# A change to a kernel

A Trainium2 kernel in raw Bass. Each change is traced through the code before it is run; then its result is given, and at the end why.

## The inputs

From the reference program:

~~~python
kernel_name = 'mk_adaln_ffn_d2_seqx_r8_7d9d22'
~~~

The reference program's inputs, by name, type and shape:

~~~text
x: float32 [64, 32, 512]
itok_B_0_7: int32 [64]
itok_B_2182_4065: int32 [64]
itok_B_6_15: int32 [64]
_lenS: int32 [64]
L0_cond_W_sess: float32 [8, 32, 64]
L0_cond_b_sess: float32 [8, 64]
L0_cond_W2: float32 [64, 32]
L0_cond_b2: float32 [32]
L0_ffn_qweight: int32 [64, 512]
L0_ffn_qzeros: int32 [4, 64]
L0_ffn_scales: float16 [4, 512]
L0_ffn_bias: float16 [512]
L1_cond_base_weight: float32 [512, 512]
L1_cond_base_bias: float32 [512]
L1_cond_lora_A_w: float32 [32, 16, 512]
L1_cond_lora_B_w: float32 [32, 512, 16]
L1_ffn_W: float32 [512, 512]
L1_ffn_b: float32 [512]
L1_ffn_A: float32 [512, 32]
L1_ffn_Bmat: float32 [32, 512]
L1_ffn_LiMEs: float32 [8, 32]
~~~

## The kernel

This version passes the check below. Parts that the changes do not touch are left out, as marked.

~~~python
from contextlib import ExitStack
import concourse.bass as bass
from concourse import mybir
F32 = mybir.dt.float32
F32R = mybir.dt.float32r
F16 = mybir.dt.float16
I32 = mybir.dt.int32
ALU = mybir.AluOpType
ACT = mybir.ActivationFunctionType
AX = mybir.AxisListType
P = 128
def adaln_ffn_program(nc, x, sess_ids, seq_lens, lora_ids, chan_counts, W_sess, b_sess, W2, b2,
                      qweight, qzeros, scales, bias16_in, Wb, bb, lora_A, lora_B, W, b, A, Bmat, LiMEs, out):
    NB, C, D = x.shape
    NT = NB * C // P
    BT = P // C
    NS, _, HID = W_sess.shape
    NA, RK, _ = lora_A.shape
    KC = D // P
    R32, NE = A.shape[1], LiMEs.shape[0]
    RH = BT * RK
    NZ = 2 * NE + R32
    ZW = 64
# ... lines 24 to 32 left out
    with ExitStack() as ctx:
        def sb(name, shape, dt):
            return ctx.enter_context(nc.sbuf_tensor(name, shape, dt))
        def sem(name):
            return ctx.enter_context(nc.semaphore(name))
        x_all = sb("x_all", [P, NT, D], F32)
# ... lines 39 to 43 left out
        az = sb("az", [P, 2, 2 * BT, KC, 2, RK], F32R)
        gel = sb("gel", [P, 2, D], F32)
        wide = sb("wide", [P, D], F32)
        W16 = sb("W16", [P, KC, D], F16)
        c16 = sb("c16", [P, D], F16)
        cT16 = sb("cT16", [P, D], F16)
# ... lines 50 to 62 left out
        ident = sb("ident", [P, P], F32)
# ... lines 64 to 82 left out
        ones2 = sb("ones2", [2, P], F32)
        bb_raw = sb("bb_raw", [P, KC], F32)
        bz = sb("bz", [P, NE], F32)
        small = sb("small", [P, 16], F32)
        oddp = sb("oddp", [P, 1], F32)
        lrow = sb("lrow", [P, R32], F32)
        rowsel = sb("rowsel", [P, 2], F32)
        W_raw = [x_all[:, 12 + 2 * i:14 + 2 * i, :] for i in range(2)]
        Wb_raw = x_all[:, 8:12, :]
        lB_raw = [x_all[:, 4 + m, :].rearrange("p (a j r) -> p a j r", j=KC, r=RK) for m in range(KC)]
        lA_raw = x_all[:, 12:16, :]
# ... lines 94 to 96 left out
        lBs = xT_part(4, 2 * KC * D).rearrange("p (s j n) -> p s j n", s=2, j=KC)
        staged = xT_part(8, 6 * D).rearrange("p (i n) -> p i n", i=6)
        L_st = staged[:, 0:4, :].rearrange("p (m s) n -> p m s n", m=2)
        Lz_st = staged[:, 4, :].rearrange("p (m s w) -> p m s w", m=KC, s=2)
        f32r_row = staged[:, 5, :]
# ... lines 102 to 113 stand in the diff
        b_raw = W16_raw[0:NS, 2 * KC * R32:2 * KC * R32 + HID]
        bm_raw, crow = wide[:, :], wide[:, :]
        zall_flat = zall[:, :, :].rearrange("p t c -> p (t c)")
        sel_terms = zall_flat[:, 0:4 * NB].rearrange("p (i t j) -> p i t j", i=4, j=BT)
        fAT = zall_flat[0:R32, 4 * NB:4 * NB + D].rearrange("r (j p) -> r j p", j=KC)
        z_T = zall_flat[0:ZW, 0:D]
        L_rows = WT[:, :, :, :].rearrange("p s k d -> p (s k d)").rearrange("p (u h d) -> p u h d", u=NW, h=2)
        zp = Wbs[:, 0, :, :].rearrange("p k d -> p (k d)").rearrange("p (t a r) -> p t a r", t=NT, r=R32).bitcast(F32)
        zT = Wbs[:, 1, :, :].rearrange("p k d -> p (k d)").rearrange("p (t c) -> p t c", t=NT)
        BD = gel[:, 0, :]
        zw = gel[:, 1, :].rearrange("p (t r) -> p t r", t=NT)
        rt = W16_raw.rearrange("p (i n) -> p i n", n=NT * NE)
        ps = [ctx.enter_context(nc.psum_tensor(f"ps{i}", [P, D], F32)) for i in range(3)]
        ps_ct = ctx.enter_context(nc.psum_tensor("ps_ct", [P, 2 * D], F16))
        ps += [ps_ct[:, :].bitcast(F32)]
# ... lines 129 to 137 stand in the diff
                     "crow_in", "bz_in", "Bm", "lrow", "x0", "x1", "x2", "x3", "x4"] + [f"lB{m}" for m in range(KC)]
# ... lines 139 to 146 stand in the diff
        s_Gp, s_Ghi, s_Glo = sem("G_psum"), sem("G_hi"), sem("G_lo")
        s_Lp, s_Lhi, s_Llo = sem("L_psum"), sem("L_hi"), sem("L_lo")
# ... lines 149 to 155 stand in the diff
        s_wg = [sem(f"wsel_in{u}") for u in range(NW)]
        s_lzd = [sem("lz_in0"), sem("lz_in1")]
        s_Lr = [sem(f"L_rows_in{u}") for u in range(NW)]
        s_az = [sem("az_in0"), sem("az_in1")]
        s_gate, s_wbd = sem("gather_gate"), sem("wbd_ready")
        s_hid, s_gelu, s_cond, s_mask, s_c16, s_ctp, s_cT, s_ffn, s_f16, s_b16, s_x1, s_xTp, s_hi, s_lo = (
            sem(n) for n in ("hid_psum", "gelu_done", "cond_psum", "tmask", "c16_ready", "ct_psum", "cT_ready",
                             "ffn_psum", "f16_ready", "f16_biased", "x1_ready", "x1T_psum", "x1T_hi", "x1T_lo"))
        s_hz, s_zlo, s_zsum, s_hm, s_hTp, s_hThi, s_hTlo, s_l48, s_zc = (
            sem(n) for n in ("hz_psum", "hz_lo_copied", "hz_summed", "h_masked", "hT_psum", "hT_hi", "hT_lo", "z_psum", "z_ready"))
        s_main, s_evac = sem("main_psum"), sem("main_added")
        s_rp, s_ra, s_rv = sem("routing_psum"), sem("routing_act"), sem("routing_dve")
        s_zones, s_zph, s_zs, s_zTp, s_zTs = (sem(n) for n in ("zp_ones", "zp_hi", "zp_split", "zT_psum", "zT_ready"))
        s_zmm, s_fin, s_out = sem("delta_psum"), sem("out_ready"), sem("out_stored")
# ... lines 170 to 177 left out
        def in_group(t):
            return "x0" if t < 2 else "x1" if t < 4 else f"x{t // 4 + 1}"
        @block.sync
        def _(sp):
            def load_x(name, a, b):
                sp.dma_start(x_all[:, a:b, :], x_rows[a * P:b * P, :].rearrange("(a p) t -> p a t", p=P)).then_inc(dma[name], 16)
            for i, ids in ((0, sess_ids), (3, chan_counts)):
                sp.dma_start(ids_i[0:1, i, :], row(ids)).then_inc(dma["ids"], 16)
            for i in range(2):
                sp.dma_start(W_raw[i], W[2 * i * P:2 * (i + 1) * P, :].rearrange("(m p) o -> p m o", p=P)).then_inc(dma[f"W{i}"], 16)
            for i in range(2):
                sp.dma_start(Wb_raw[:, 2 * i:2 * i + 2, :],
                             Wb.rearrange("(p j) d -> p j d", j=KC)[:, 2 * i:2 * i + 2, :]).then_inc(dma[f"Wb{i}"], 16)
# ... lines 191 to 218 stand in the diff
                             L_st[:, m % 2, :, :].bitcast(F32)).then_inc(s_L_st[m % 2], 16)
            store_L(0)
            sp.wait_ge(s_Lz, 1)
            sp.dma_start(L_z_dram.rearrange("(m p) w -> p m w", p=P),
                         Lz_st.rearrange("p m s w -> p m (s w)").bitcast(F32)).then_inc(s_Lz_st, 16)
            def fetch_az(t):
                if t >= 2:
                    sp.wait_ge(s_hz, t - 1)
                for j in range(BT):
                    a = sp.value_load(ids_i[0:1, 2, BT * t + j:BT * t + j + 1], min_val=0, max_val=NA - 1)
                    sp.dma_start(az[:, t % 2, j:j + 1].rearrange("p j k s r -> p j (k s r)").bitcast(F32),
                                 AT[:, bass.ds(a, 1)].rearrange("p a k s r -> p a (k s r)").bitcast(F32)).then_inc(s_az[t % 2], 16)
            sp.wait_ge(s_Alo, KC)
            fetch_az(0)
            load_x("x4", 12, 16)
            store_L(1)
            sp.wait_ge(s_Bm_split, 1)
            sp.dma_start(crow, row(b).to_broadcast([P, D])).then_inc(dma["crow_in"], 16)
# ... lines 237 to 241 left out
            for t in FINISH:
                sp.wait_ge(s_fin, finished[t])
                sp.dma_start(out_rows[t * P:(t + 1) * P, :], x_all[:, t, :]).then_inc(s_out, 16)
            for m in range(2):
                sp.wait_ge(s_L_st[m], 16 * KC // 2)
            sp.wait_ge(s_out, 16 * NT)
        @block.gpsimd
        def _(pool):
            count = [0]
            def link(ins):
                count[0] += 1
                ins.then_inc(s_pool, 1)
                pool.wait_ge(s_pool, count[0])
# ... lines 255 to 259 left out
            nc.gpsimd.memset(ones2[:, :], 1.0).then_inc(s_const, 1)
            link(nc.gpsimd.memset(ident[:, :], 0.0))
            nc.gpsimd.affine_select(out=ident[:, :], in_=ident[:, :], compare_op=ALU.not_equal, fill=1.0, base=0,
                                    pattern=[[-1, P]], channel_multiplier=1).then_inc(s_const, 1)
# ... lines 264 to 268 left out
            pool.sem_inc(s_masks, 1)
            link(nc.gpsimd.memset(W2bd[:, :, :], 0.0))
            pool.sem_inc(s_masks, 1)
# ... lines 272 to 283 left out
            def make_wbd(t):
# ... lines 285 to 287 left out
                nc.gpsimd.tensor_tensor(
                    wbd[:, t % 2, :, :], wsel[:, t % NW, :].unsqueeze(1).to_broadcast([P, 2, HID]),
                    mch[:, t, :].unsqueeze(2).to_broadcast([P, 2, HID]), ALU.mult).then_inc(s_wbd, 1)
# ... lines 291 to 305 left out
            pool.wait_ge(s_ids, 1)
# ... lines 307 to 311 left out
            pool.sem_inc(s_masks, 1)
            band(rowsel[:, :], [[-1, 2]], 1, base=-3 * R32)
            pool.sem_inc(s_masks, 1)
# ... lines 315 to 330 left out
            pool.sem_inc(s_masks, 1)
            nc.gpsimd.memset(zp[:, :, 3, 2:R32], 0.0).then_inc(s_zones, 1)
# ... lines 333 to 336 left out
        def _(act):
            def copy(dst, src):
                return nc.scalar.activation(dst, src, ACT.Copy)
# ... lines 340 to 344 left out
            act.wait_ge(s_masks, 2)
            for h in range(2):
# ... lines 347 to 357 stand in the diff
                     lB_raw[m].rearrange("p a j r -> p j a r")).then_inc(s_lBhi, 1)
            def L_hi(m):
                act.wait_ge(s_Lp, m + 1)
                if m >= 2:
                    act.wait_ge(s_L_st[m % 2], 16)
                copy(L_st[:, m % 2, 0, :], L_bank[m][:, :]).then_inc(s_Lhi, 1)
            def A_hi(k):
                act.wait_ge(s_Ap, k + 1)
                copy(AT[:, :, k, 0, :], A_bank[k][:, :].rearrange("p (a r) -> p a r", r=RK)).then_inc(s_Ahi, 1)
            def gelu(t):
# ... lines 368 to 374 stand in the diff
                    nc.scalar.activation(gel[:, p, :], ps_hid[p][:, :], ACT.Gelu,
                                         bias=bsess[:, 2 * t + p:2 * t + p + 1]).then_inc(s_gelu, 1)
            def f_copy(t):
                act.wait_ge(s_ffn, t + 1)
                if t == 0:
                    act.wait_ge(s_deq, 1)
                else:
                    act.wait_ge(s_x1, t)
                copy(f16[:, :], ps_f[:, :]).then_inc(s_f16, 1)
            def z_lo(t):
                act.wait_ge(s_hz, t + 1)
                if t > 0:
                    act.wait_ge(s_hTp, t)
                copy(zlo, ps_z[:, P:2 * P]).then_inc(s_zlo, 1)
            def hT_hi(t):
                act.wait_ge(s_hTp, t + 1)
                copy(xT_all[:, t, NX - 1, :], ps_z[:, 2 * P:3 * P]).then_inc(s_hThi, 1)
            def x_hi(t):
                act.wait_ge(s_xTp, t + 1)
                if t == 4:
                    act.wait_ge(s_Lp, KC)
                    act.wait_ge(s_Lzp, 1)
                if t == 8:
                    for m in range(2):
                        act.wait_ge(s_L_st[m], 16 * KC // 2)
                    act.wait_ge(s_Lz_st, 16)
# ... lines 401 to 434 stand in the diff
            nc.scalar.activation(rt[:, 3, :], rt[:, 4, :], ACT.Exp, scale=-2.0).then_inc(s_ra, 1)
            for q in range(4):
                act.wait_ge(s_zTp, q + 1)
                copy(zT[:, 4 * q:4 * q + 4, :].rearrange("p t c -> p (t c)"), ps[5 + q % 2][:, :]).then_inc(s_zTs, 1)
        @block.vector
        def _(dve):
            count = [0]
            def link(ins):
                count[0] += 1
                ins.then_inc(s_chain, 1)
                dve.wait_ge(s_chain, count[0])
            def tt(o, a, bb_, op):
                return nc.vector.tensor_tensor(o, a, bb_, op)
            def ts_(o, a, s1, s2, op0, op1=None):
                return nc.vector.tensor_scalar(o, a, s1, s2, op0, op1) if op1 is not None else \
                    nc.vector.tensor_scalar(o, a, s1, None, op0)
# ... lines 451 to 455 left out
            nc.vector.tensor_copy(ids_row, ids_i[0:1, :, :].rearrange("p i n -> p (i n)")).then_inc(s_row, 1)
            dve.wait_ge(s_masks, 1)
            nc.vector.tensor_copy(ident16[:, :], ident[:, :]).then_inc(s_const, 1)
# ... lines 459 to 462 left out
            link(ts_(q_shift[:, 0:1], pid_i[:, 3:4], 4, None, ALU.logical_shift_left))
            link(nc.vector.tensor_copy(oddp[:, :], pid_f[:, 3:4]))
            link(tt(m2[:, :], m32[:, 0:2], m32[:, 2:4], ALU.add))
            link(nc.vector.tensor_copy(m4[:, :, :], m32[:, :].unsqueeze(1).to_broadcast([P, 4, BT])))
            link(tt(m4[:, 2, :], m16[:, 0, :], m16[:, 1, :], ALU.add))
            dve.wait_ge(s_idp, 1)
            link(tt(sel_terms, ids_f.rearrange("p i (t j) -> p i t j", j=BT),
                    m4[:, :, :].unsqueeze(2).to_broadcast([P, 4, NT, BT]), ALU.mult))
            link(nc.vector.tensor_reduce(sel[:, 0:4, :], sel_terms, AX.X, ALU.add))
            link(ts_(sel[:, 4, :], sel[:, 0, :], float(C), pid_f[:, 1:2], ALU.mult, ALU.add))
            link(nc.vector.tensor_copy(idx_w[:, :], sel[:, 4, :]))
            link(ts_(sel[:, 4, :], sel[:, 2, :], float(RK), pid_f[:, 2:3], ALU.mult, ALU.add))
            link(nc.vector.tensor_copy(idx_l[:, :], sel[:, 4, :]))
            link(ts_(sel[:, 4, :], sel[:, 3, :], pid_f[:, 1:2], None, ALU.is_gt))
# ... lines 477 to 490 stand in the diff
                nc.vector.memset(Rz[:, part, :, NZ:ZW].bitcast(F32), 0.0)
            link(nc.vector.tensor_copy(Rz[:, 0, :, 2 * NE:NZ], fA[:, :, :]))
            link(lo_of(Rz[:, 1, :, 2 * NE:NZ], fA[:, :, :], Rz[:, 0, :, 2 * NE:NZ]))
            dve.wait_ge(s_D2p, 1)
            d2 = ps[2][:, 0:KC * NE].rearrange("p (j e) -> p j e", e=NE)
            link(nc.vector.tensor_copy(Rz[:, 0, :, NE:2 * NE], d2))
# ... lines 497 to 510 stand in the diff
                return tt(W16[:, c, :], f16[:, :], scale16[:, :], ALU.mult)
            def lB_lo(m):
                rows = slice(m * P, (m + 1) * P)
                dve.wait_ge(s_lBhi, m + 1)
# ... lines 515 to 530 stand in the diff
                dve.wait_ge(s_Lhi, m + 1)
                lo_of(L_st[:, m % 2, 1, :], L_bank[m][:, :], L_st[:, m % 2, 0, :]).then_inc(s_Llo, 1)
            def A_lo(k):
# ... lines 534 to 544 stand in the diff
                bbw = bb_raw[:, :].unsqueeze(2).to_broadcast([P, KC, P])
                link(nc.vector.tensor_copy(bbB[:, 0, :, :], bbw))
                tt(bbB[:, 1, :, :], bbw, bbB[:, 0, :, :].bitcast(F32), ALU.subtract).then_inc(s_bbB, 1)
                dve.wait_ge(dma["Bm"], 16)
                link(ts_(bm_raw[:, :], bm_raw[:, :], 0.5, None, ALU.mult))
                link(nc.vector.tensor_copy(Bstk[:, :], bm_raw[:, :]))
                lo_of(Bstk[P // 2:P, :], bm_raw[P // 2:P, :], Bstk[P // 2:P, :]).then_inc(s_Bm_split, 1)
            def L_z():
                dve.wait_ge(s_Lzp, 1)
                lzp = ps[7][:, 0:KC * ZW].rearrange("p (m w) -> p m w", w=ZW)
                link(nc.vector.tensor_copy(Lz_st[:, :, 0, :], lzp))
                lo_of(Lz_st[:, :, 1, :], lzp, Lz_st[:, :, 0, :]).then_inc(s_Lz, 1)
            def constant_z():
                dve.wait_ge(s_czp, 1)
                dve.wait_ge(dma["bz_in"], 16)
                link(nc.vector.tensor_copy(cz[:, :], ps_z[:, 0:NZ]))
                tt(cz[:, 0:NE], cz[:, 0:NE], bz[:, :], ALU.add).then_inc(s_cz, 1)
            def constant_row():
# ... lines 563 to 568 stand in the diff
                link(nc.vector.tensor_copy(f32r_row[last, :], crow[last, :]))
                link(lo_of(crow[last, :], crow[last, :], f32r_row[last, :]))
                link(ts_(crow[last, :], crow[last, :], rowsel[last, 1:2], None, ALU.mult))
                stt(Bstk[last, :], f32r_row[last, :].bitcast(F32), rowsel[last, 0:1], crow[last, :],
                    ALU.mult, ALU.add).then_inc(s_bst, 1)
            def sum_hz(t):
                dve.wait_ge(s_zlo, t + 1)
                tt(zsum[:, :], ps_z[:, 0:P], zlo, ALU.add).then_inc(s_zsum, 1)
            def mask_h(t):
                dve.wait_ge(s_zsum, t + 1)
                if t > 0:
                    dve.wait_ge(s_hTp, t)
                tt(hm2[:, :, :], zsum[:, 0:RH].unsqueeze(1).to_broadcast([P, 2, RH]),
                   hmask[:, :, :].rearrange("p j r -> p (j r)").unsqueeze(1).to_broadcast([P, 2, RH]), ALU.mult).then_inc(s_hm, 1)
            def f_bias(t):
                dve.wait_ge(s_f16, t + 1)
                if t == 0:
                    dve.wait_ge(dma["bias"], 16)
                tt(f16[:, :], f16[:, :], bias16[:, :], ALU.add).then_inc(s_b16, 1)
            def make_x1(t):
                dve.wait_ge(s_b16, t + 1)
                tt(x_all[:, t, :], x_all[:, t, :], f16[:, :], ALU.add).then_inc(s_x1, 1)
            def time_mask(t):
                if t > 0:
                    dve.wait_ge(s_c16, t)
                ts_(mask16[:, :], iota16[:, :], sel[:, 1, t:t + 1], None, ALU.is_lt).then_inc(s_mask, 1)
            def make_c(t):
                dve.wait_ge(s_cond, t + 1)
                dve.wait_ge(s_mask, t + 1)
                if t == 0:
                    dve.wait_ge(dma["w2"], 16 * 3)
                else:
                    dve.wait_ge(s_ctp, t)
                stt(c16[:, :], ps_c[:, :], b2col[:, :], mask16[:, :], ALU.add, ALU.mult).then_inc(s_c16, 1)
            def hT_lo(t):
                dve.wait_ge(s_hThi, t + 1)
                lo = slice(P // 2, P)
                lo_of(xT_all[lo, t, NX - 1, :], ps_z[lo, 2 * P:3 * P], xT_all[lo, t, NX - 1, :]).then_inc(s_hTlo, 1)
            def add_z(t):
                dve.wait_ge(s_l48, t + 1)
                tt(zall[:, t, :], zsum[:, ZW:ZW + NZ], ps_z[:, 3 * P:3 * P + NZ], ALU.add).then_inc(s_zc, 1)
            def cT_copy(t):
                dve.wait_ge(s_ctp, t + 1)
                if t > 0:
                    dve.wait_ge(s_ffn, t)
                nc.vector.tensor_copy(cT16[:, :], ps_ct[:, 0:D]).then_inc(s_cT, 1)
            def x_lo(t):
                dve.wait_ge(s_hi, t + 1)
                lo_of(xT_all[:, t, KC:2 * KC, :].rearrange("p k c -> p (k c)"), ps_x[:, :],
                      xT_all[:, t, 0:KC, :].rearrange("p k c -> p (k c)")).then_inc(s_lo, 1)
            def add_main(t):
                dve.wait_ge(s_main, t + 1)
# ... lines 621 to 644 stand in the diff
                    add_z(n - 3)
                if n - 1 < NT:
                    f_bias(n - 1)
                if 2 <= n < NT + 2:
# ... lines 649 to 663 stand in the diff
                    time_mask(n + 1)
                if n < NT:
# ... lines 666 to 671 stand in the diff
            def signal(ins):
                steps[0] += 1
# ... lines 674 to 680 left out
            def bc(ap):
                return ap.unsqueeze(2).to_broadcast(ne3)
            Hs, dl = zall[:, :, 0:NE], zall[:, :, NE:2 * NE]
            link(nc.vector.tensor_reduce(small[:, 10:11], Hs, AX.XY, ALU.max, apply_absolute_value=True))
            link(nc.vector.tensor_reduce(small[:, 11:12], dl, AX.XY, ALU.max, apply_absolute_value=True))
            signal(ts_(small[:, 0:2], small[:, 10:12], oddp[:, 0:1], None, ALU.mult))
# ... lines 687 to 700 left out
            dve.wait_ge(s_masks, 5)
# ... lines 702 to 728 left out
            link(tt(zw, zall[:, :, 2 * NE:NZ], ps[6][:, :].rearrange("p (t r) -> p t r", t=NT), ALU.mult))
            for q in range(4):
                tiles = slice(4 * q, 4 * q + 4)
                z4 = zw[:, tiles, :].unsqueeze(2)
                nc.vector.tensor_copy(zp[:, tiles, 0:3:2, :].bitcast(F32R), z4.to_broadcast([P, 4, 2, R32])).then_inc(s_zph, 1)
                dve.wait_ge(s_zph, q + 1)
                tt(zp[:, tiles, 1:2, :].bitcast(F32R), z4, zp[:, tiles, 0:1, :], ALU.subtract).then_inc(s_zs, 1)
            for t in FINISH:
                dve.wait_ge(s_zmm, finished[t])
                tt(x_all[:, t, :], x_all[:, t, :], delta_bank[t][:, :], ALU.add).then_inc(s_fin, 1)
        @block.tensor
        def _(pe):
            mm = nc.tensor.matmul
# ... lines 742 to 750 stand in the diff
                    for m in range(2 * i, 2 * i + 2):
                        last = nc.tensor.transpose(W_bank[j][:, m * P:(m + 1) * P],
                                                   W_raw[i][:, m % 2, :].rearrange("p (c j) -> p j c", j=KC)[:, j, :], ident[:, :])
# ... lines 754 to 757 left out
            nc.tensor.transpose(ps[6][0:R32, 0:NE], li_raw[:, :], ident[0:NE, 0:NE])
            for j in range(KC):
                last = nc.tensor.transpose(ps[7][0:R32, j * P:(j + 1) * P], fA[:, j, :], ident[:, :])
            last.then_inc(s_fAp, 1)
            def D2():
                pe.wait_ge(s_fA, 1)
                pe.wait_ge(s_WTlo, KC - 1)
                for j in range(KC):
                    last = mm(ps[2][:, j * NE:(j + 1) * NE], fAT[:, j, :], liT[:, :], start=j == 0, stop=j == KC - 1,
                              skip_group_check=True)
                last.then_inc(s_D2p, 1)
            def b_session():
                pe.wait_ge(dma["bsess_in"], 16)
                oh = onehot[:, :].rearrange("s (n a) -> s a n", a=2)
# ... lines 772 to 784 stand in the diff
                    if j == KC - 1:
                        last.then_inc(s_Gp, 1)
            def z_columns(bank, operand, done):
                pe.wait_ge(s_Rz, 1)
                pe.wait_ge(s_WTlo, KC)
                for j in range(KC):
                    for q, (a, c) in enumerate(pairs):
                        last = mm(bank[0:ZW, :], Rz[:, a, j, :], operand[:, c, j, :], start=j == 0 and q == 0, stop=j == KC - 1 and q == 2)
                last.then_inc(done, 1)
            def z_back(bank, copied, done):
                pe.wait_ge(copied, 1)
                for m in range(KC):
                    last = nc.tensor.transpose(bank[:, m * ZW:(m + 1) * ZW], z_T[:, m * P:(m + 1) * P], ident[0:ZW, 0:ZW])
                last.then_inc(done, 1)
            def L(m, done):
                rows = slice(m * P, (m + 1) * P)
                pe.wait_ge(s_lBlo, m + 1)
                pe.wait_ge(*done)
                for j in range(KC):
                    for q, (a, c) in enumerate(pairs):
                        last = mm(L_bank[m][:, :], lBs[:, a, j, rows], WT[:, c, j, :],
                                  start=j == 0 and q == 0, stop=j == KC - 1 and q == 2)
                last.then_inc(s_Lp, 1)
# ... lines 808 to 819 left out
            def hidden(t):
# ... lines 821 to 831 left out
            def cond(t):
                pe.wait_ge(s_gelu, 2 * t + 2)
                if t == 0:
                    pe.wait_ge(dma["w2"], 16 * 3)
                    pe.wait_ge(s_Rz, 1)
                else:
                    pe.wait_ge(s_c16, t)
                for p in range(2):
                    last = mm(ps_c[2 * C * p:2 * C * p + 2 * C, :], W2bd[:, :, :].rearrange("p a s -> p (a s)"),
                              gel[:, p, :], start=True, stop=True)
                last.then_inc(s_cond, 1)
            def c_transposes(t):
                pe.wait_ge(s_c16, t + 1)
                if t == 0:
                    pe.wait_ge(s_const, 3)
                    pe.wait_ge(s_Gz, 2)
                else:
                    pe.wait_ge(s_cT, t)
                for c in range(KC):
                    last = nc.tensor.transpose(ps_ct[:, c * P:(c + 1) * P],
                                               c16[:, :].rearrange("p (m k) -> p k m", k=KC)[:, c, :], ident16[:, :])
                last.then_inc(s_ctp, 1)
            def ffn(t):
                pe.wait_ge(s_cT, t + 1)
                if t == 0:
                    pe.wait_ge(s_deq, 1)
                    pe.wait_ge(s_Llo, 1)
                else:
                    pe.wait_ge(s_f16, t)
                for c in range(KC):
                    last = mm(ps_f[:, :], cT16[:, c * P:(c + 1) * P], W16[:, c, :], start=c == 0, stop=c == KC - 1)
                last.then_inc(s_ffn, 1)
# ... lines 864 to 870 stand in the diff
                    last = nc.tensor.transpose(ps_x[:, k * P:(k + 1) * P], x_all[:, t, k * P:(k + 1) * P], ident[:, :])
                last.then_inc(s_xTp, 1)
            def h_and_z(t):
                pe.wait_ge(s_lo, t + 1)
                pe.wait_ge(s_az[t % 2], 16 * BT * (t // 2 + 1))
                if t == 0:
                    pe.wait_ge(s_cz, 1)
                    pe.wait_ge(s_Gz, 2)
                else:
                    pe.wait_ge(s_zc, t)
                for k in range(KC):
                    if k == KC - 1:
                        for kk in range(KC):
                            mm(ps_z[:, 0:P], xT_all[:, t, KC + kk, :], az[:, t % 2, :, kk, 0, :],
# ... lines 885 to 888 left out
            def h_transpose(t):
                pe.wait_ge(s_hm, t + 1)
                nc.tensor.transpose(ps_z[:, 2 * P:3 * P], hm2[:, :, :].rearrange("p a r -> p (a r)"), ident[:, :]).then_inc(s_hTp, 1)
# ... lines 892 to 898 left out
            def main(t, first, n):
                dst = main_bank[t][:, :]
                for i in range(first, first + n):
                    if i < NP:
# ... lines 903 to 906 left out
                        mm(dst, xT_all[:, t, a * KC + j, :], G[:, c, j, :], start=i == 0, stop=False, skip_group_check=True)
                    else:
                        if i == NP:
                            pe.wait_ge(s_Lr[t % NW], 16 * (t // NW + 1))
                        last = mm(dst, xT_all[:, t, NX - 1, :], L_rows[:, t % NW, i - NP, :], start=False,
# ... lines 912 to 951 stand in the diff
                ffn(n - 1)
                h_to_z(n - 3)
                h_and_z(n - 2)
                cond(n)
# ... lines 956 to 958 left out
                x1_transposes(n - 1)
                h_transpose(n - 2)
                main(t, at + (3 if n % 3 < 2 else 2), 2)
                c_transposes(n)
            ffn(NT - 1)
# ... lines 964 to 981 left out
            mm(ps[6][0:2, 0:P], small[:, 0:2], ident[:, :], start=True, stop=True).then_inc(s_rp, 1)
# ... lines 983 to 986 left out
            mm(ps[6][:, 0:2], ones2[:, :], small[0:2, 6:8], start=True, stop=True).then_inc(s_rp, 1)
# ... lines 988 to 993 left out
            nc.tensor.transpose(ps[6][:, 0:P], rt[:, 2, :], ident[:, :]).then_inc(s_rp, 1)
            main(9, 12, 2)
            pe.wait_ge(s_rv, R_WT)
            mm(ps[6][:, :], rt[:, 5, :], BD, start=True, stop=True).then_inc(s_rp, 1)
# ... lines 998 to 1020 left out
            def delta(t, after=None):
# ... lines 1022 to 1024 left out
                mm(delta_bank[t][:, :], zT[:, t, :], Bstk[:, :], start=t < 7, stop=True, skip_group_check=True).then_inc(s_zmm, 1)
# ... lines 1026 to 1063 left out
~~~

## The check

Each version is built for the chip and then run in the instruction-level simulator with its race detector on. The run must end, and the outputs must be finite and agree with the reference within bounds. A version can fail by a data race, a semaphore race, a deadlock, NaN or inf, wrong values, a read of memory that it has not written, or a refusal by the build. The simulator fills memory that was never written with NaN and refuses most reads of bytes that still belong to an earlier tile.

## Change 1, to the kernel above

~~~diff
--- before.py
+++ after.py
@@ -102,12 +102,12 @@
         bbB = xT_part(11, 2 * KC * P).rearrange("p (s j n) -> p s j n", s=2, j=KC)
         ids_row = gel[0:1, 0, 0:4 * NB]
         q_i = wide[:, :].bitcast(I32)
-        q_nib = [gel[:, i, :].bitcast(I32) for i in range(2)]
-        qz_nib = gel[:, 1, :].bitcast(I32).rearrange("p (e m) -> p e m", e=8)
+        zero16, scale16 = (x_all[:, 2, :].bitcast(F16)[:, i * D:(i + 1) * D] for i in range(2))
+        q_nib = [x_all[:, 8 + i, :].bitcast(I32) for i in range(2)]
+        qz_nib = x_all[:, 9, :].bitcast(I32).rearrange("p (e m) -> p e m", e=8)
         zlo = hm2[:, :, :].rearrange("p a r -> p (a r)")
         blk = wsel[:, 0:2, :].rearrange("p a (t e) -> p (a t) e", e=NE)
         qz_i = hm2[:, 0, :].bitcast(I32)
-        zero16, scale16 = c16, cT16
         W16_raw = W16[:, :, :].rearrange("p k d -> p (k d)").bitcast(F32)
         fA = W16_raw[:, 0:KC * R32].rearrange("p (j r) -> p j r", j=KC)
         li_raw = W16_raw[0:NE, KC * R32:(KC + 1) * R32]
@@ -129,9 +129,9 @@
         ps += [ctx.enter_context(nc.psum_tensor(f"ps{i}", [P, D], F32)) for i in range(4, 8)]
         ps_hid, ps_c, ps_f, ps_x, ps_z = ps[0:2], ps[2], ps[4], ps[5], ps[6]
         W_bank = ps[0:4]
-        ids_f = ps[1][:, 0:4 * NB].rearrange("p (i n) -> p i n", i=4)
+        ids_f = ps[4][:, 0:4 * NB].rearrange("p (i n) -> p i n", i=4)
         G_bank = ps[4:8]
-        L_bank = [ps[4], ps[5], ps[7], ps[7]]
+        L_bank = [ps[4], ps[6], ps[7], ps[7]]
         A_bank = [ps[5], ps[6], ps[5], ps[6]]
         main_bank = [ps[7]] * NI + [ps[i] for i in (0, 1, 2, 3, 7, 4, 0, 1, 5, 2, 3)]
         names_dma = ["ids", "w2", "bsess_in", "W0", "W1", "fA", "li", "q", "qz", "sc", "bias", "lA", "Wb0", "Wb1", "bb",
@@ -139,8 +139,8 @@
         dma = {n: sem("dma_" + n) for n in names_dma}
         s_L_st = [sem("L_stored0"), sem("L_stored1")]
         s_Lz_st = sem("L_z_stored")
-        s_const, s_masks, s_row, s_idp, s_ids, s_deq = (sem(n) for n in (
-            "const_ready", "masks_ready", "ids_row", "ids_psum", "ids_ready", "dequant_done"))
+        s_const, s_masks, s_row, s_idp, s_ids, s_deq, s_qz, s_z16 = (sem(n) for n in (
+            "const_ready", "masks_ready", "ids_row", "ids_psum", "ids_ready", "dequant_done", "zero_nibbles", "zeros_f16"))
         s_pool, s_chain = sem("pool_chain"), sem("dve_chain")
         s_Wtr, s_WThi, s_WTlo = sem("W_psum"), sem("WT_hi"), sem("WT_lo")
         s_Wbhi, s_Wblo, s_lBhi, s_lBlo = sem("Wb_hi"), sem("Wb_lo"), sem("lB_hi"), sem("lB_lo")
@@ -149,7 +149,7 @@
         s_Ap, s_Ahi, s_Alo = sem("A_psum"), sem("AT_hi"), sem("AT_lo")
         s_bsp, s_bs, s_fAp, s_fA, s_D2p, s_Rz = (sem(n) for n in (
             "bsess_psum", "bsess_ready", "fA_psum", "fAT_ready", "D2_psum", "Rz_ready"))
-        s_GzTp, s_GzT, s_Gzp, s_Gz = (sem(n) for n in ("G_zT_psum", "G_zT_copied", "G_z_psum", "G_z_ready"))
+        s_GzTp, s_GzT, s_Gzp, s_Gzhi, s_Gz = (sem(n) for n in ("G_zT_psum", "G_zT_copied", "G_z_psum", "G_z_hi", "G_z_ready"))
         s_LzTp, s_LzT, s_Lzp, s_Lz = (sem(n) for n in ("L_zT_psum", "L_zT_copied", "L_z_psum", "L_z_ready"))
         s_bbB, s_czp, s_cz, s_crowp, s_crow = (sem(n) for n in ("bbB_ready", "cz_psum", "cz_ready", "crow_psum", "crow_ready"))
         s_Bm_split, s_bst = sem("Bm_split"), sem("Bmat_split")
@@ -191,28 +191,24 @@
             def load_lB(m):
                 sp.dma_start(lB_raw[m].rearrange("p a j r -> p a (j r)"),
                              lora_B[m * (NA // KC):(m + 1) * (NA // KC)].rearrange("a (p j) r -> p a (j r)", j=KC)).then_inc(dma[f"lB{m}"], 16)
-            load_lB(0)
             sp.dma_start(q_i, qweight.unsqueeze(1).to_broadcast([D // 8, 2, D])).then_inc(dma["q"], 16)
-            for g in range(KC):
-                part = slice(P // KC * g, P // KC * (g + 1))
-                sp.dma_start(qz_i[part, :], qzeros[g:g + 1, :].to_broadcast([P // KC, D // 8])).then_inc(dma["qz"], 16)
-                sp.dma_start(scale16[part, :], scales[g:g + 1, :].to_broadcast([P // KC, D])).then_inc(dma["sc"], 16)
+            sp.dma_start(qz_i, qzeros.unsqueeze(1).to_broadcast([KC, P // KC, D // 8])).then_inc(dma["qz"], 16)
             load_x("x0", 0, 2)
-            for m in range(1, KC):
+            sp.dma_start(scale16[:, :], scales.unsqueeze(1).to_broadcast([KC, P // KC, D])).then_inc(dma["sc"], 16)
+            for m in range(KC):
                 load_lB(m)
             sp.wait_ge(s_Wtr, KC)
             sp.dma_start(lA_raw, lora_A.rearrange("a r d -> (a r) d").rearrange("(m p) d -> p m d", p=P)).then_inc(dma["lA"], 16)
             sp.dma_start(bias16[:, :], row(bias16_in).to_broadcast([P, D])).then_inc(dma["bias"], 16)
-            load_x("x1", 2, 4)
             sp.dma_start(bb_raw[:, :], bb.rearrange("(p j) -> p j", j=KC)).then_inc(dma["bb"], 16)
             sp.dma_start(bz[:, :], row(b)[:, 0:NE].to_broadcast([P, NE])).then_inc(dma["bz_in"], 16)
             sp.dma_start(lrow[:, :], LiMEs.unsqueeze(0).to_broadcast([P // NE, NE, R32])).then_inc(dma["lrow"], 16)
-            sp.wait_ge(s_deq, 1)
-            sp.dma_start(bm_raw, Bmat.unsqueeze(0).to_broadcast([BT, R32, D])).then_inc(dma["Bm"], 16)
-            sp.wait_ge(s_Wblo, KC)
-            load_x("x3", 8, 12)
             sp.wait_ge(s_lBlo, KC)
             load_x("x2", 4, 8)
+            sp.wait_ge(s_deq, 1)
+            load_x("x1", 2, 4)
+            sp.dma_start(bm_raw, Bmat.unsqueeze(0).to_broadcast([BT, R32, D])).then_inc(dma["Bm"], 16)
+            load_x("x3", 8, 12)
             def store_L(m):
                 sp.wait_ge(s_Llo, m + 1)
                 sp.dma_start(L_dram[m * P:(m + 1) * P, :].rearrange("p (s n) -> p s n", s=2),
@@ -347,11 +343,24 @@
                 act.dma_start(W2bd[HID * h:HID * h + HID, h, :], W2).then_inc(dma["w2"], 16)
             act.dma_start(b2col[:, :],
                           b2.rearrange("(n a) -> n a", a=1).unsqueeze(0).to_broadcast([BT, C, 1])).then_inc(dma["w2"], 16)
-            for j in range(KC):
+            act.wait_ge(s_const, 2)
+            nc.scalar.activation(small[0:2, 8:9], ident[0:2, 0:1], ACT.Gelu)
+            def WT_hi(j):
                 act.wait_ge(s_Wtr, j + 1)
                 copy(WT[:, 0, j, :], W_bank[j][:, :]).then_inc(s_WThi, 1)
+            def Wb_hi(j):
                 act.wait_ge(dma[f"Wb{j // 2}"], 16)
                 copy(Wbs[:, 0, j, :], Wb_raw[:, j, :]).then_inc(s_Wbhi, 1)
+            WT_hi(0)
+            WT_hi(1)
+            Wb_hi(0)
+            WT_hi(2)
+            Wb_hi(1)
+            WT_hi(3)
+            Wb_hi(2)
+            Wb_hi(3)
+            act.wait_ge(s_qz, 1)
+            copy(zero16[:, :].rearrange("p (m e) -> p e m", e=8), qz_nib).then_inc(s_z16, 1)
             def lB_hi(m):
                 act.wait_ge(dma[f"lB{m}"], 16)
                 copy(lBs[:, 0, :, m * P:(m + 1) * P].rearrange("p j (a r) -> p j a r", r=RK),
@@ -368,7 +377,7 @@
                 act.wait_ge(s_hid, t + 1)
                 if t == 0:
                     act.wait_ge(s_bs, 1)
-                    act.wait_ge(s_deq, 1)
+                    act.wait_ge(s_idp, 1)
                 else:
                     act.wait_ge(s_cond, t)
                 for p in range(2):
@@ -401,34 +410,50 @@
                     act.wait_ge(s_bst, 1)
                     act.wait_ge(s_crowp, 1)
                 copy(xT_all[:, t, 0:KC, :].rearrange("p k c -> p (k c)"), ps_x[:, :]).then_inc(s_hi, 1)
+            def G_z_hi():
+                act.wait_ge(s_Gzp, 1)
+                for par in range(2):
+                    copy(az[:, par, BT:2 * BT].rearrange("p j k s r -> p k j s r")[:, :, :, 0, :],
+                         ps[3][:, 0:KC * ZW].rearrange("p (k j r) -> p k j r", k=KC, r=RK)).then_inc(s_Gzhi, 1)
             lB_hi(0)
             lB_hi(1)
+            gelu(0)
+            lB_hi(2)
+            lB_hi(3)
             for k in range(KC):
                 act.wait_ge(s_Gp, k + 1)
                 copy(G[:, 0, k, :], G_bank[k][:, :]).then_inc(s_Ghi, 1)
-            lB_hi(2)
-            lB_hi(3)
+            act.wait_ge(s_GzTp, 1)
+            copy(z_T, ps[3][0:ZW, :]).then_inc(s_GzT, 1)
             L_hi(0)
-            gelu(0)
-            for k in range(KC):
-                A_hi(k)
-            for n in range(1, NT + 2):
+            G_z_hi()
+            A_hi(0)
+            A_hi(1)
+            gelu(1)
+            act.wait_ge(s_LzTp, 1)
+            act.wait_ge(s_Gzp, 1)
+            copy(z_T, ps[7][0:ZW, :]).then_inc(s_LzT, 1)
+            A_hi(2)
+            f_copy(0)
+            A_hi(3)
+            x_hi(0)
+            L_hi(1)
+            gelu(2)
+            f_copy(1)
+            L_hi(2)
+            x_hi(1)
+            L_hi(3)
+            z_lo(0)
+            hT_hi(0)
+            for n in range(3, NT + 2):
                 if n < NT:
                     gelu(n)
-                if n == 1:
-                    L_hi(1)
-                if n == 2:
-                    L_hi(3)
                 if n - 1 < NT:
                     f_copy(n - 1)
-                if n == 1:
-                    L_hi(2)
-                if n >= 2:
-                    z_lo(n - 2)
+                z_lo(n - 2)
                 if n - 1 < NT:
                     x_hi(n - 1)
-                if n >= 2:
-                    hT_hi(n - 2)
+                hT_hi(n - 2)
             act.wait_ge(s_rv, R_LOGITS)
             nc.scalar.activation(rt[:, 1, :], rt[:, 0, :], ACT.Exp).then_inc(s_ra, 1)
             act.wait_ge(s_rv, R_DIFF)
@@ -477,14 +502,28 @@
             tt(mch[:, :, :], sel[:, 4, :].unsqueeze(2).to_broadcast([P, NT, 2]),
                m2[:, :].unsqueeze(1).to_broadcast([P, NT, 2]), ALU.mult).then_inc(s_ids, 1)
             ts_(onehot[:, :], ids_f[0:NS, 0, :], pid_f[0:NS, 0:1], None, ALU.is_equal).then_inc(s_ids, 1)
-            for j in range(KC):
+            def WT_lo(j):
                 dve.wait_ge(s_WThi, j + 1)
                 lo_of(WT[:, 1, j, :], W_bank[j][:, :], WT[:, 0, j, :]).then_inc(s_WTlo, 1)
+            def Wb_lo(j):
                 dve.wait_ge(s_Wbhi, j + 1)
                 lo_of(Wbs[:, 1, j, :], Wb_raw[:, j, :], Wbs[:, 0, j, :]).then_inc(s_Wblo, 1)
+            WT_lo(0)
+            WT_lo(1)
             dve.wait_ge(s_fAp, 1)
             link(nc.vector.tensor_copy(liT[:, :], ps[6][0:R32, 0:NE]))
             nc.vector.tensor_copy(fAT[:, :, :].rearrange("r j p -> r (j p)"), ps[7][0:R32, :]).then_inc(s_fA, 1)
+            Wb_lo(0)
+            WT_lo(2)
+            Wb_lo(1)
+            WT_lo(3)
+            Wb_lo(2)
+            Wb_lo(3)
+            dve.wait_ge(dma["qz"], 16)
+            dve.wait_ge(s_Wblo, KC)
+            for e in range(8):
+                last = ts_(qz_nib[:, e, :], qz_i[:, :], 4 * e, 15, ALU.logical_shift_right, ALU.bitwise_and)
+            last.then_inc(s_qz, 1)
             dve.wait_ge(s_WTlo, KC)
             for part in range(2):
                 nc.vector.tensor_copy(Rz[:, part, :, 0:NE], WT[:, part, :, 0:NE].bitcast(F32))
@@ -497,14 +536,10 @@
             lo_of(Rz[:, 1, :, NE:2 * NE], d2, Rz[:, 0, :, NE:2 * NE]).then_inc(s_Rz, 1)
             dve.wait_ge(s_bsp, 1)
             nc.vector.tensor_copy(bsess[:, :], ps[1][:, 0:2 * NT]).then_inc(s_bs, 1)
-            dve.wait_ge(dma["qz"], 64)
-            for e in range(8):
-                last = ts_(qz_nib[:, e, :], qz_i[:, :], 4 * e, 15, ALU.logical_shift_right, ALU.bitwise_and)
-            link(last)
-            link(nc.vector.tensor_copy(zero16[:, :].rearrange("p (m e) -> p e m", e=8), qz_nib))
             dve.wait_ge(dma["q"], 16)
             link(ts_(q_i, q_i, q_shift[:, 0:1], None, ALU.logical_shift_right))
-            dve.wait_ge(dma["sc"], 64)
+            dve.wait_ge(s_z16, 1)
+            dve.wait_ge(dma["sc"], 16)
             def unpack(c):
                 link(ts_(q_nib[c % 2], q_i, 4 * c, 15, ALU.logical_shift_right, ALU.bitwise_and))
                 link(tt(f16[:, :], q_nib[c % 2], zero16[:, :], ALU.subtract))
@@ -515,16 +550,12 @@
                 lo_of(lBs[:, 1, :, rows].rearrange("p j (a r) -> p j a r", r=RK), lB_raw[m].rearrange("p a j r -> p j a r"),
                       lBs[:, 0, :, rows].rearrange("p j (a r) -> p j a r", r=RK)).then_inc(s_lBlo, 1)
             link(unpack(0))
-            link(unpack(1))
             lB_lo(0)
             lB_lo(1)
+            link(unpack(1))
             for k in range(KC):
                 dve.wait_ge(s_Ghi, k + 1)
                 lo_of(G[:, 1, k, :], G_bank[k][:, :], G[:, 0, k, :]).then_inc(s_Glo, 1)
-            dve.wait_ge(s_GzTp, 1)
-            nc.vector.tensor_copy(z_T, ps[3][0:ZW, :]).then_inc(s_GzT, 1)
-            link(unpack(2))
-            unpack(3).then_inc(s_deq, 1)
             lB_lo(2)
             lB_lo(3)
             def L_lo(m):
@@ -534,11 +565,10 @@
                 dve.wait_ge(s_Ahi, k + 1)
                 lo_of(AT[:, :, k, 1, :], A_bank[k][:, :].rearrange("p (a r) -> p a r", r=RK), AT[:, :, k, 0, :]).then_inc(s_Alo, 1)
             def G_z():
-                dve.wait_ge(s_Gzp, 1)
                 gz = ps[3][:, 0:KC * ZW].rearrange("p (k j r) -> p k j r", k=KC, r=RK)
                 for par in range(2):
                     dst = az[:, par, BT:2 * BT].rearrange("p j k s r -> p k j s r")
-                    link(nc.vector.tensor_copy(dst[:, :, :, 0, :], gz))
+                    dve.wait_ge(s_Gzhi, par + 1)
                     lo_of(dst[:, :, :, 1, :], gz, dst[:, :, :, 0, :]).then_inc(s_Gz, 1)
             def bb_and_Bmat():
                 dve.wait_ge(dma["bb"], 16)
@@ -563,6 +593,7 @@
                 dve.wait_ge(s_crowp, 1)
                 dve.wait_ge(dma["crow_in"], 16)
                 tt(crow, crow, ps[7][:, :], ALU.add).then_inc(s_crow, 1)
+            def constant_rows_of_Bstk():
                 dve.wait_ge(s_crow, 1)
                 dve.wait_ge(s_masks, 4)
                 last = slice(3 * R32, P)
@@ -621,24 +652,40 @@
                 tt(x_all[:, t, :], x_all[:, t, :], main_bank[t][:, :], ALU.add).then_inc(s_evac, 1)
             dve.wait_ge(s_masks, 3)
             time_mask(0)
+            make_c(0)
+            time_mask(1)
             L_lo(0)
             G_z()
+            link(unpack(2))
+            cT_copy(0)
+            unpack(3).then_inc(s_deq, 1)
             A_lo(0)
             A_lo(1)
-            make_c(0)
-            time_mask(1)
-            dve.wait_ge(s_LzTp, 1)
-            nc.vector.tensor_copy(z_T, ps[7][0:ZW, :]).then_inc(s_LzT, 1)
             A_lo(2)
             A_lo(3)
-            cT_copy(0)
+            f_bias(0)
+            make_x1(0)
+            make_c(1)
+            time_mask(2)
+            L_z()
+            x_lo(0)
+            L_lo(1)
+            cT_copy(1)
             bb_and_Bmat()
-            for n in range(1, NT + 3):
-                if n == 1:
-                    L_z()
-                    L_lo(1)
-                if n == 2:
-                    L_lo(3)
+            f_bias(1)
+            make_x1(1)
+            L_lo(2)
+            make_c(2)
+            time_mask(3)
+            constant_z()
+            x_lo(1)
+            L_lo(3)
+            sum_hz(0)
+            mask_h(0)
+            cT_copy(2)
+            hT_lo(0)
+            constant_row()
+            for n in range(3, NT + 3):
                 if n >= 6 and n % 3 == 0:
                     add_main(n // 3 - 2)
                 if n >= 3:
@@ -649,15 +696,10 @@
                     sum_hz(n - 2)
                 if n - 1 < NT:
                     make_x1(n - 1)
-                if n == 1:
-                    constant_z()
-                    L_lo(2)
                 if 2 <= n < NT + 2:
                     mask_h(n - 2)
                 if n < NT:
                     make_c(n)
-                if n == 2:
-                    constant_row()
                 if n - 1 < NT:
                     x_lo(n - 1)
                 if n + 1 < NT:
@@ -666,6 +708,8 @@
                     cT_copy(n)
                 if 2 <= n < NT + 2:
                     hT_lo(n - 2)
+                if n == 4:
+                    constant_rows_of_Bstk()
             dve.wait_ge(s_zc, NT)
             link(tt(zall[:, :, 0:2 * NE], zall[:, :, 0:2 * NE], cz[:, 0:2 * NE].unsqueeze(1).to_broadcast([P, NT, 2 * NE]), ALU.add))
             steps = [0]
@@ -742,9 +786,8 @@
             pairs = ((0, 0), (0, 1), (1, 0))
             pe.wait_ge(s_const, 1)
             pe.wait_ge(s_row, 1)
-            mm(ps[1][:, 0:4 * NB], ones2[0:1, :], ids_row, start=True, stop=True).then_inc(s_idp, 1)
+            mm(ps[4][:, 0:4 * NB], ones2[0:1, :], ids_row, start=True, stop=True).then_inc(s_idp, 1)
             pe.wait_ge(s_const, 2)
-            pe.wait_ge(s_ids, 2)
             for i in range(2):
                 pe.wait_ge(dma[f"W{i}"], 16)
                 for j in range(KC):
@@ -772,13 +815,14 @@
                 for a in range(2):
                     last = mm(ps[1][HID * a:HID * a + HID, 0:2 * NT], b_raw[:, :], oh[:, a, :], start=True, stop=True)
                 last.then_inc(s_bsp, 1)
-            for j in range(KC):
+            def G_products(j):
                 pe.wait_ge(s_WTlo, j + 1)
                 pe.wait_ge(s_Wblo, j + 1)
+                if j == 0:
+                    pe.wait_ge(s_ids, 2)
                 for k in range(KC):
                     if j == 0 and k == 2:
-                        D2()
-                        b_session()
+                        pe.wait_ge(s_fA, 1)
                     for q, (a, c) in enumerate(pairs):
                         last = mm(G_bank[k][:, :], Wbs[:, a, j, k * P:(k + 1) * P], WT[:, c, j, :],
                                   start=j == 0 and q == 0, stop=j == KC - 1 and q == 2, skip_group_check=True)
@@ -864,7 +908,7 @@
             def x1_transposes(t):
                 pe.wait_ge(s_x1, t + 1)
                 if t == 0:
-                    pe.wait_ge(s_Llo, 2)
+                    pe.wait_ge(s_Alo, 3)
                 else:
                     pe.wait_ge(s_lo, t)
                 for k in range(KC):
@@ -912,40 +956,46 @@
                                   stop=i == NP + 1, skip_group_check=True)
                         if i == NP + 1:
                             last.then_inc(s_main, 1)
+            G_products(0)
+            D2()
+            b_session()
+            G_products(1)
+            G_products(2)
+            hidden(0)
+            G_products(3)
             z_columns(ps[3], Wbs, s_GzTp)
+            cond(0)
             L(0, (s_Glo, 1))
-            hidden(0)
             z_back(ps[3], s_GzT, s_Gzp)
             A_transposes(0, (s_Glo, 2))
             A_transposes(1, (s_Glo, 3))
-            cond(0)
+            hidden(1)
             pe.wait_ge(s_lBlo, KC)
             pe.wait_ge(s_Glo, 4)
             z_columns(ps[7], lBs, s_LzTp)
+            c_transposes(0)
             A_transposes(2, (s_Alo, 1))
             A_transposes(3, (s_Alo, 2))
-            c_transposes(0)
-            hidden(1)
-            z_back(ps[7], s_LzT, s_Lzp)
-            L(1, (s_Alo, 3))
             ffn(0)
             cond(1)
+            z_back(ps[7], s_LzT, s_Lzp)
+            L(1, (s_Alo, 4))
+            x1_transposes(0)
+            c_transposes(1)
+            hidden(2)
+            L(2, (s_Lz, 1))
+            ffn(1)
+            cond(2)
             pe.wait_ge(s_bbB, 1)
-            pe.wait_ge(s_Alo, 4)
+            pe.wait_ge(s_Llo, 2)
             constant(ps_z[:, 0:ZW], lambda c, j: Rz[:, c, j, :], s_czp)
-            L(2, (s_Lz, 1))
-            c_transposes(1)
-            x1_transposes(0)
-            hidden(2)
+            x1_transposes(1)
             L(3, (s_Llo, 3))
-            ffn(1)
             h_and_z(0)
-            cond(2)
+            c_transposes(2)
             pe.wait_ge(s_Llo, 4)
+            h_transpose(0)
             constant(ps[7][:, :], lambda c, j: WT[:, c, j, :], s_crowp)
-            x1_transposes(1)
-            h_transpose(0)
-            c_transposes(2)
             for n in range(3, NT):
                 t, at = n // 3 - 1, 5 * (n % 3)
                 hidden(n)
~~~

### Trace

1. Hunks in order.
 - Aliases: `zero16, scale16` move to `x_all[:, 2]`; `q_nib` and `qz_nib` to `x_all[:, 8:10]`.
 - `ids_f` moves from `ps[1]` to `ps[4]`; `L_bank[1]` from `ps[5]` to `ps[6]`.
 - New semaphores: `s_qz`, `s_z16`, `s_Gzhi`.
 - SP: one DMA each for `qz` and `sc`; x1, x2, x3 and Bm reordered.
 - ACT: Gelu preload into `small[0:2, 8:9]`, WT/Wb reordered, zero copy, `G_z_hi`, new prologue for n below 3.
 - `gelu(0)` waits `s_idp` in place of `s_deq`.
 - DVE: WT/Wb split, `s_qz`, unpack reordered, `constant_row` split, new prologue.
 - PE: `s_ids` wait moved into `G_products(0)`, D2 and b_session after it, `x1_transposes(0)` waits `s_Alo` 3, new prologue.

2. Nibble memory. `Wb_raw` is `x_all[:, 8:12]`. The DVE runs `dve.wait_ge(s_Wblo, KC)` before writing `qz_nib`, and each Wb_lo follows its Wb_hi, so both readers are done. `q_nib[1]` is the same row as `qz_nib`; unpack(0) and unpack(1) come after `dve.wait_ge(s_z16, 1)`, which follows the ACT read. `zero16` takes the first 1024 bytes of the 2048-byte row 2 and `scale16` the other half. x0 loads rows 0 and 1 only. x1 and x3 load after `sp.wait_ge(s_deq, 1)`, the last reader of both areas.

3. DMA counts. `qz` and `sc` each get one increment of 16, and both waits now read 16. Source [4, 32, 64] fills 128 rows of 64; `scales` fills 128 rows of 512. Group g covers partitions 32g to 32g+31, as before.

4. ids in `ps[4]`. W transposes write `ps[0:4]` and fA/li transposes write ps6 and ps7, so none needs `s_ids`. The first rewrite of ps4 is G_products(0), after `pe.wait_ge(s_ids, 2)`, the count met by the onehot read. ps6 and ps7 are rewritten at k == 2 after `pe.wait_ge(s_fA, 1)`. D2 writes ps2 after `s_WTlo` 3.

5. `gel` and W16. `ids_row` sits in `gel`; `s_idp` 1 means the matmul has read it. fA, li and b_raw sit in W16; unpack(0) comes after `s_bsp`, `s_fAp` and the linked Rz reads.

6. Does hidden(0) overwrite `bsess` in ps1 before the DVE copy? Formerly L(0)'s `s_Glo` 1 stood before it and implied `s_bs`. Now hidden(0) follows G_products(2), whose `s_WTlo` 3 and `s_Wblo` 3 do not imply it. The waits inside hidden are left out (lines 821 to 831), so this is not decided by the printed lines.

7. z_T. ACT writes it after `s_GzTp`, and PE has read fAT in D2 before that. The second write waits `s_LzTp` and `s_Gzp`, the latter meaning z_back has finished reading the first contents. The ps3 chain is WT_lo(3), z_columns, ACT copy, z_back, G_z, c_transposes(0) with `s_Gz` 2; each link has a wait.

8. G_z across two engines. ACT issues par 0 and par 1, each reading ps3. DVE waits `s_Gzhi` par+1, so its par 0 `lo_of` may read ps3 while ACT's par 1 copy reads it. Data is safe: both only read, and `az` destinations differ (s=0, s=1; par 0, par 1). The Trainium skill's PSUM page says that two engines reading one bank and quadrant at once collide on silicon, so a real bank overlap is possible. DVE first does L_lo(0), 512 fp32 after `s_Lhi` 1, while ACT does two 256-element copies. In time these are near each other; no line forbids the overlap. It is a conflict only if the detector counts read against read.

9. Cross-engine prologue, first part. PE: G0, D2, b_session, G1, G2, hidden(0), G3, z_columns, cond(0), L(0), z_back. ACT reaches gelu(0) after lB_hi(1), whose DMAs have no SP wait before them. DVE needs lBhi 2, then `s_Ghi`, then lBhi 4; ACT produces lBhi 4 after gelu(0), and hidden(0) does not need G_lo in any printed wait. make_c(0) needs cond(0), issued before L(0). No cycle.

10. Second part. A_transposes(0) on ps5 waits `s_Glo` 2, A(1) on ps6 waits 3. c_transposes(0) needs c16 1 and Gz 2; DVE then runs unpack(2), cT_copy(0), unpack(3), A_lo(0), A_lo(1), which frees A(2) and A(3). ACT f_copy(0) precedes A_hi(3); ffn(0) needs cT 1, deq 1, Llo 1, none of which needs A_lo(3). `f16` is free after `s_deq`. L(1) on ps6 waits `s_Alo` 4; x1_transposes(0) on ps5 waits `s_Alo` 3, the last ps5 reader.

11. Third part. x_hi(0) precedes L_hi(1) on ACT, and PE issues L(1) before x1_transposes(0); make_x1(0) comes after A_lo(3) on DVE. L_hi(2) waits `s_L_st[0]` 16, from store_L(0) after x3. L_hi(3) waits `s_L_st[1]`, from store_L(1) after `s_Lz` and `s_Alo` 4. bbB is made after cT_copy(1), before PE needs it; cond(2) is issued before that wait. constant on ps6 waits `s_Llo` 2. h_and_z(0) waits `s_cz` 1 and `s_Gz` 2; `s_cz` comes before x_lo(1). L(3) waits `s_Llo` 3. h_transpose(0) waits `s_hm` 1, after L_lo(3), sum_hz(0), mask_h(0). The ps7 constant waits `s_Llo` 4.

12. Loop from n = 3. Already done: time_mask(3), make_c(2), cT_copy(2), x_lo(1), f_bias(1), sum_hz(0), hT_lo(0). The n = 3 trip takes time_mask(4), make_c(3), f_bias(2), sum_hz(1), add_z(0): no index is skipped or repeated. A middle trip, n = 9, and the tail to NT+2 = 18 keep the old body.

13. Late rows of Bstk. `constant_rows_of_Bstk` runs at n == 4 and uses staged row 5, in xT tile 10. x_hi(10) runs at n = 11, and a printed wait on `s_bst` guards some x_hi. Whether main(0) waits `s_crow` or something later is in left-out lines 903 to 906.

14. Gelu preload reads `ident` after `s_const` 2 and writes a scratch column of `small`, far before any printed use. The int32 to fp16 ACT copy holds values 0 to 15, exact.

15. Weighing. Values, counts, aliases and queue order hold on every printed line. The riskiest new access in data terms is the `qz_nib` write over `Wb_raw`, closed by `dve.wait_ge(s_Wblo, KC)`. Doubts stay, chiefly read against read on ps3 (step 8) and hidden(0) on ps1 (step 6, unseen waits). Neither is a certain failure; the forecast is a narrow pass, with an unordered bank access the likeliest failure.

Verdict before the run: it passes the check (chance of passing: 60 in 100).

### Result

The version failed with a data race.

~~~text
PsumBankConflict: PSUM bank conflict (core 0): DVE READ(ps_ct) and the earlier Activation READ(ps_ct) both use PSUM bank 3, partitions 0-31, and nothing orders them: the earlier instruction is Activation instruction #32 and engine DVE is only synchronized with Activation instructions through #31.
Prior Instruction I-1551 : ACT Activation out=[dt.float32r@az_set+1536:[[2048, 128], [32, 4], [128, 4], [1, 16]]] in=[dt.float32@ps_ct_set:[[512, 128], [1, 256]], 0, 1, 0] func=ActivationFunctionType.Copy  update:S[G_z_hi]++1
Current Instruction I-1939 : DVE TensorTensor wait:S[G_z_hi]>=1 out=[dt.float32r@az_set+528:[[2048, 128], [32, 4], [128, 4], [1, 16]]] in=[dt.float32@ps_ct_set:[[512, 128], [1, 256]], dt.float32@az_set+512:[[2048, 128], [32, 4], [128, 4], [1, 16]]] op=AluOpType.subtract  update:S[G_z_ready]++1
~~~

## Trying a fix

Step 8 found this fault: `dve.wait_ge(s_Gzhi, par + 1)` covers Activation only through #31, while the par 1 copy, #32, still reads bank 3. Both reads need an order, so `G_z` must wait for `G_z_hi` 2. No other printed pair of DVE and Activation reads shows this slip.

~~~diff
--- before.py
+++ after.py
@@ -569,5 +569,5 @@
                 for par in range(2):
                     dst = az[:, par, BT:2 * BT].rearrange("p j k s r -> p k j s r")
-                    dve.wait_ge(s_Gzhi, par + 1)
+                    dve.wait_ge(s_Gzhi, 2)
                     lo_of(dst[:, :, :, 1, :], gz, dst[:, :, :, 0, :]).then_inc(s_Gz, 1)
             def bb_and_Bmat():
~~~

Both copies in `G_z_hi` finish before either DVE subtraction reads `ps[3]`, and `c_transposes(0)` still waits `s_Gz` 2. The count 2 is reachable: Activation issues the two copies back to back and waits for nothing from DVE between them, so no cycle arises. The remaining risk is a later fault that this one hid, such as the late `constant_rows_of_Bstk` or the left-out waits in `hidden` and `main`. A pass is likelier than not. Chance of passing: 76 in 100.

The patched version passed the check.

The run confirms that waiting for both copies clears the race; the patched version was not run on a chip. The patch cures the fault. It gives up only the overlap of DVE's par 0 subtraction with ACT's par 1 copy, which is the forbidden one, and keeps the split of `G_z` over two engines. The second trip's wait is then already met. The pass also leaves no deadlock or hidden second fault under the check.

## Why change 1 failed

The deciding rule is on the Trainium skill's PSUM page and in the message: two engines may not use one bank and quadrant at once, and reads against reads count. Before the change DVE did both the copy and the subtract in `G_z`, linked on one queue, so only one engine read the bank there.

A chip would be harmed if the reads meet in time: the page measured ScalarE-read with VectorE-read raising `PSUM_COLLISION` on 20/20 executes, with colliding readers mostly getting wrong data. This kernel's timing on a chip is not run.

The trace in hindsight. Step 8 found the pair and then discounted it. It called the data safe because "both only read", and ended "It is a conflict only if the detector counts read against read". The PSUM page it cited includes reads against reads and reports wrong data from colliding readers, so "Data is safe" was false. Step 7's "each link has a wait" holds between the links it lists; the missing order lies inside the `G_z` link. Step 15 then called the doubt uncertain and chose a pass. Its sentence that counts "hold on every printed line" was false: the count `par + 1` in `dve.wait_ge(s_Gzhi, par + 1)` is 1 on the first trip and leaves the par 1 copy unordered.

Step 6 left open whether hidden(0) overwrites ps1 before the `bsess` copy. The patched version has the same order there, and its run reported nothing.

To carry over. When two engines touch one PSUM bank in the same 32-partition quadrant, check that every pair of their accesses has an order, in one direction or the other; two reads collide too. A wait for the access that produced the operand does not cover a later read that the other engine issues on the same bank and quadrant.
